# A change to a kernel

A Trainium2 kernel in raw Bass. Each change is traced through the code before it is run; then its result is given, and at the end why.

## The inputs

From the reference program:

~~~python
kernel_name = 'mk_seq_preln_d1_jaxref_r4_37a244'
_drawn_inputs = setup_inputs
def setup_inputs(seed: int=0):
    np.random.seed(seed)
    _w = jnp.asarray
    def _L0_attn_setup():
        import jax, jax.numpy as jnp
        import numpy as np
        EPS = 1e-06
        def _feature_map(x):
            return jax.nn.elu(x) + 1.0
        key = jax.random.key(seed)
        ks = jax.random.split(key, 4)
        B, L, C = (4, 2048, 256)
        s = 1.0 / np.sqrt(C)
        x = jax.random.normal(ks[0], (B, L, C), dtype=jnp.float32)
        Wq = jax.random.normal(ks[1], (C, C), dtype=jnp.float32) * s
        Wk = jax.random.normal(ks[2], (C, C), dtype=jnp.float32) * s
        Wv = jax.random.normal(ks[3], (C, C), dtype=jnp.float32) * s
        bq = jnp.zeros((C,), jnp.float32)
        bk = jnp.zeros((C,), jnp.float32)
        bv = jnp.zeros((C,), jnp.float32)
        return {'x': x, 'Wq': Wq, 'bq': bq, 'Wk': Wk, 'bk': bk, 'Wv': Wv, 'bv': bv}
    _L0_attn_in = _L0_attn_setup()
    def _L0_ffn_setup():
        import jax, jax.numpy as jnp
        import numpy as np
        D_MODEL = 256
        NUM_EXPERTS = 8
        HIDDEN = 1024
        TOP_K = 2
        key = jax.random.key(seed)
        ks = jax.random.split(key, 6)
        x = jax.random.normal(ks[0], (2, 256, D_MODEL), dtype=jnp.float32)
        gate_w = jax.random.normal(ks[1], (NUM_EXPERTS, D_MODEL), dtype=jnp.float32) * (1.0 / np.sqrt(D_MODEL))
        w1 = jax.random.normal(ks[2], (NUM_EXPERTS, HIDDEN, D_MODEL), dtype=jnp.float32) * (1.0 / np.sqrt(D_MODEL))
        b1 = jax.random.normal(ks[3], (NUM_EXPERTS, HIDDEN), dtype=jnp.float32) * 0.01
        w2 = jax.random.normal(ks[4], (NUM_EXPERTS, D_MODEL, HIDDEN), dtype=jnp.float32) * (1.0 / np.sqrt(HIDDEN))
        b2 = jax.random.normal(ks[5], (NUM_EXPERTS, D_MODEL), dtype=jnp.float32) * 0.01
        return {'x': x, 'gate_w': gate_w, 'w1': w1, 'b1': b1, 'w2': w2, 'b2': b2}
    _L0_ffn_in = _L0_ffn_setup()
    _d = {'L0_attn_x': _L0_attn_in['x'], 'L0_attn_Wq': _L0_attn_in['Wq'], 'L0_attn_bq': _L0_attn_in['bq'], 'L0_attn_Wk': _L0_attn_in['Wk'], 'L0_attn_bk': _L0_attn_in['bk'], 'L0_attn_Wv': _L0_attn_in['Wv'], 'L0_attn_bv': _L0_attn_in['bv'], 'L0_ffn_gate_w': _L0_ffn_in['gate_w'], 'L0_ffn_w1': _L0_ffn_in['w1'], 'L0_ffn_b1': _L0_ffn_in['b1'], 'L0_ffn_w2': _L0_ffn_in['w2'], 'L0_ffn_b2': _L0_ffn_in['b2']}
    _x0 = _d['L0_attn_x']
    _d['L0_attn_x'] = jax.random.normal(jax.random.fold_in(jax.random.key(seed), 1), (1, 4096, 256), dtype=_x0.dtype)
    del _x0
    return _d
def setup_inputs(seed=0):
    import zlib
    import numpy as np
    out = dict(_drawn_inputs(seed))
    spreads = {'L0_attn_bq': (0.0, 0.8), 'L0_attn_bk': (0.0, 0.8), 'L0_attn_bv': (0.0, 0.1)}
    factors = {'L0_attn_Wq': 2.801, 'L0_ffn_b1': 8.0, 'L0_ffn_b2': 8.0}
    for name, (base, spread) in spreads.items():
        noise = np.random.default_rng([zlib.crc32(name.encode()), seed]).standard_normal(out[name].shape)
        drawn = base * np.exp(spread * noise) if base else spread * noise
        out[name] = jnp.asarray(drawn.astype(out[name].dtype))
    for name, factor in factors.items():
        out[name] = (out[name] * factor).astype(out[name].dtype)
    return out
~~~

## The kernel

This version passes the check below. Parts that the changes do not touch are left out, as marked.

~~~python
from contextlib import ExitStack
import concourse.bass as bass
from concourse import mybir
ALU = mybir.AluOpType
ACT = mybir.ActivationFunctionType
AX = mybir.AxisListType
F32 = mybir.dt.float32
F16 = mybir.dt.float16
I32 = mybir.dt.int32
RMAX = bass.bass_isa.ReduceOp.max
P = 128
GT = 4
LN_EPS = 1e-5
ATT_EPS = 1e-6
ZBOUND = 16.0
ZSCALE = 1024.0
TOP = 2.0 ** 14
TINY = 1e-12
def dyn(i, n=1):
    return bass.DynSlice(i, n)
def early(number, count):
    return isinstance(number, int) and number < count
def staged(eng, n, steps, turn=2, alike=None):
    alike = alike or n
    lags = max(lag for _, lag in steps)
    def slot(i, u, number=None):
        for f, lag in steps:
            if number is None or lag <= number < n + lag:
                back = -((u - lag) // turn)
                f(i - back if back else i, (u - lag) % turn)
    for k in range(4):
        slot(k // turn, k % turn, k)
    with eng.Fori(4 // turn, alike // turn) as i:
        for u in range(turn):
            slot(i, u)
    for k in range(alike // turn * turn, n + lags):
        slot(k // turn, k % turn, k)
def attention_moe(nc, x, wq, bq, wk, bk, wv, bv, gate_w, w1, b1, w2, b2, out):
    T, C = x.shape
    E = gate_w.shape[2]
    HC = b1.shape[2]
    CC = C // P
    NH = 8
    D = C // NH
    HB = P // D
    NG = T // (GT * P)
    TS = 2 * P
    PAIRS, SINGLES = 2 * T // TS, E
    NT = PAIRS + SINGLES
    CAP = T + P
    ROW = C + 16
    COMB, TOK = C, C + E
    assert PAIRS % 4 == 0
    RING = 4
    VW = D + 1
    NHC = HB * VW
    PIECE = HC * C
    assert 2 * E == 2 * NG and NG % 2 == 0
    scratch = nc.dram_tensor("rows_by_expert", [E * CAP + TS, ROW], I32, kind="Internal").ap()
    qt_dram = nc.dram_tensor("q_transposed", [NG, P, CC * GT * P], F32, kind="Internal").ap()
    x_v = x.rearrange("(g p j) c -> g p (j c)", p=P, j=GT)
    out_v = out.rearrange("(g p j) c -> g p (j c)", p=P, j=GT)
    with ExitStack() as ctx:
        def sb(name, shape, dt=F32, scope=ctx):
            return scope.enter_context(nc.sbuf_tensor(name, shape, dt))
        def sem(name):
            return ctx.enter_context(nc.semaphore(name))
        ps = ctx.enter_context(nc.psum_tensor("ps", [P, 8, 512], F32))
# ... lines 69 to 111 left out
        qt = sb("qt_ring", [P, 2, CC, GT * P], scope=s12)
# ... lines 113 to 133 left out
        qrelu = sb("qrelu", [P, CC, GT * P], scope=s1)
# ... lines 135 to 152 left out
        past = [sb(f"past{k}", [1, n, E + 2], scope=s12) for k, n in enumerate((PAIRS, SINGLES))]
# ... lines 154 to 167 left out
        names = """consts kv_ones pad_out spare_out b2_in
            stats1 aggr1 rstd1 z1 zt_psum zt_sb q_psum q_act q_done kv_psum kv_biased k_act k_done kv_sum
            kvbd wabs wabs_all wscale_s wscale whi wlo
            num_psum dens rdens att x2_done stats2 aggr2 rstd2 z2_done z2t_psum z2t_sb row_data
            logit_psum gate_steps gap_exp rank_psum placed pl_steps
            h_steps h_scales b1_all tab_steps tab_p tab_s tables pads_out
            l1_psum hx_done hi_done lo_done l2_psum yu_done yv_done y_done added""".split()
        s = {n: sem(n) for n in names}
        (consts, kv_ones, pad_out, spare_out, b2_in,
         stats1, aggr1, rstd1, z1, zt_psum, zt_sb, q_psum, q_act, q_done, kv_psum, kv_biased, k_act,
         k_done, kv_sum, kvbd, wabs, wabs_all, wscale_s, wscale, whi, wlo,
         num_psum, dens, rdens, att, x2_done, stats2, aggr2, rstd2, z2_done, z2t_psum, z2t_sb,
         row_data, logit_psum, gate_steps, gap_exp, rank_psum, placed, pl_steps,
         h_steps, h_scales, b1_all, tab_steps, tab_p, tab_s, tables, pads_out,
         l1_psum, hx_done, hi_done, lo_done, l2_psum, yu_done, yv_done, y_done, added) = (s[n] for n in names)
        params_in = sem("params_in")
        x_in = [sem("x_in0"), sem("x_in1")]
        w_in = [sem("w_in0"), sem("w_in1")]
        qt_out = [sem("qt_out0"), sem("qt_out1")]
        qt_in = [sem("qt_in0"), sem("qt_in1")]
        x2_out = [sem("x2_out0"), sem("x2_out1")]
        scattered = [sem("scattered0"), sem("scattered1")]
        rows_in = [sem(f"rows_in{u}") for u in range(RING)]
        zhi, zlo, zin_psum, zin_sb, meta_done = (sem(n) for n in ("zhi", "zlo", "zin_psum", "zin_sb", "meta_done"))
        NPARAM = 8
        NCONST = 9
        pool_go, dve_go = sem("pool_go"), sem("dve_go")
        RSTEPS = 12
        GS, GAP_AT = 19, 11
        ctx.enter_context(nc.allow_low_precision(reason="row numbers, summed in float32 into int32, are exact"))
        def halves(j):
            return 1 if isinstance(j, int) and j >= PAIRS else 2
        def granules(j):
            return PAIRS + j if isinstance(j, int) and j >= PAIRS else 2 * j
        held = {}
        def expert_of(eng, name, j):
            if not (isinstance(j, int) and j >= PAIRS):
                return eng.value_load(tile_exp[0:1, dyn(j)], min_val=0, max_val=E - 1)
            if (name, j) not in held:
                held[name, j] = eng.value_load(tile_exp[0:1, dyn(j)], min_val=0, max_val=E - 1)
            return held[name, j]
        block = ctx.enter_context(nc.Block())
        @block.sync
        def _(sp):
            def load_w(i, kind):
                src = (w1 if kind == 0 else w2)[dyn(i)].rearrange("a p n -> p (a n)")
                sp.dma_start(stage[:, kind], src).then_inc(w_in[kind], 16)
# ... lines 215 to 227 left out
            sp.dma_start(scratch[E * CAP:E * CAP + TS].rearrange("(p s) r -> p s r", p=P),
                         pad[:].unsqueeze(1).broadcast_to([P, TS // P, ROW])).then_inc(spare_out, 16)
            def load_x(i, u):
                if not early(i, 1):
                    sp.wait_ge(z1, GT * (2 * i + u - 1))
                    sp.dma_start(xr[:, u].rearrange("p j c -> p (j c)"),
                                 x_v[dyn(2 * i + u)].rearrange("a p n -> p (a n)")).then_inc(x_in[u], 16)
            H2 = NG // 2
            def load2(i, u):
# ... lines 237 to 244 left out
                if not early(i, 1):
                    sp.wait_ge(num_psum, GT * (g - 1))
                sp.dma_start(qt[:, u].rearrange("p c n -> p (c n)"),
                             qt_dram[dyn(g)].rearrange("a p n -> p (a n)")).then_inc(qt_in[u], 16)
            def store_q(i, u):
                if isinstance(i, int) and 2 * i + u == NG - 1:
                    load2(0, 0)
                sp.wait_ge(q_done, CC * (2 * i + u + 1))
                sp.dma_start(qt_dram[dyn(2 * i + u)].rearrange("a p n -> p (a n)"),
                             qt[:, u].rearrange("p c n -> p (c n)")).then_inc(qt_out[u], 16)
            def load_w1(i, u):
                if not early(i, 1):
                    sp.wait_ge(wlo, 2 * i + u - 1)
                    load_w(i, u)
            staged(sp, NG, [(load_x, 0), (store_q, 3), (load_w1, 1)])
            def load_w2(i, u):
                sp.wait_ge(wlo, NG + 2 * i + u - 1)
                load_w(i + H2, u)
            def store_x2(i, u):
                sp.wait_ge(x2_done, 2 * i + u + 1)
                sp.dma_start(out_v[dyn(2 * i + u)].rearrange("a p n -> p (a n)"),
                             x2[:, u].rearrange("p j c -> p (j c)")).then_inc(x2_out[u], 16)
            staged(sp, NG, [(lambda i, u: None if early(2 * i + u, 1) else load2(i, u), 0),
                            (store_x2, 2), (load_w2, 1)])
            sp.wait_ge(tab_steps, 1)
# ... lines 270 to 277 left out
            def load_rows(i, u):
# ... lines 279 to 287 left out
                H = halves(j)
# ... lines 289 to 292 left out
        def _(pool):
# ... lines 294 to 297 left out
            g.memset(kv[:].rearrange("p j h w -> p (j h) w")[:, :, D:VW], 1.0).then_inc(kv_ones, 1)
            pool.wait_ge(consts, 3)
            g.affine_select(out=ident[:], in_=ident[:], compare_op=ALU.not_equal, fill=1.0, base=0,
                            pattern=[[-1, P]], channel_multiplier=1).then_inc(consts, 1)
# ... lines 302 to 307 left out
            g.iota(tok_ids[:], pattern=[[GT * P, NG], [1, GT]], base=0, channel_multiplier=GT).then_inc(pad_out, 1)
            def all_max(n, u):
                pool.wait_ge(wabs, n + 1)
                if not early(n, 2):
                    pool.wait_ge(wscale, n - 1)
                pool.sem_inc(pool_go, 1)
                g.partition_all_reduce(amr[:, u:u + 1], am[:, u:u + 1], P, RMAX).then_inc(wabs_all, 1)
            def low_half(e, n, kind):
                pool.wait_ge(whi, 2 * (n + 1))
                if kind == 0:
                    hi, lo = w1s[:, dyn(e), 0].rearrange("p a m n -> p (a m n)"), w1s[:, dyn(e), 1].rearrange("p a m n -> p (a m n)")
                    g.tensor_tensor(lo, stage[:, 0], hi, ALU.subtract).then_inc(wlo, 1)
                else:
                    hi = w2s[:, dyn(e), :, 0].rearrange("p a h c -> p (a h) c")
                    lo = w2s[:, dyn(e), :, 1].rearrange("p a h c -> p (a h) c")
                    g.tensor_tensor(lo, stage[:, 1].rearrange("p (h c) -> p h c", h=HC), hi,
                                    ALU.subtract).then_inc(wlo, 1)
            staged(pool, NG, [(lambda i, u: all_max(2 * i + u, u), 0), (lambda i, u: low_half(i, 2 * i + u, u), 1)])
            pool.wait_ge(h_steps, 1)
            g.partition_all_reduce(b1maxr[:], b1max[:], P, RMAX).then_inc(b1_all, 1)
            def scatter(i, u):
                n = 2 * i + u
                pool.wait_ge(placed, n + 1)
                pool.wait_ge(row_data, 2 * (n + 1))
                pool.sem_inc(pool_go, 1)
                for j in range(GT):
                    for k in range(2):
                        g.indirect_dma_start(
                            out=scratch, out_offset=bass.IndirectOffsetOnAxis(ap=idx[:, u, k, j:j + 1], axis=0),
                            in_=rows[:, u, j], in_offset=None).then_inc(scattered[u], 16)
            def low_and_scatter(i, u):
                last = isinstance(i, int) and 2 * i + u == NG - 1
                if last:
                    scatter(i, u)
                low_half(i + NG // 2, NG + 2 * i + u, u)
                if not last:
                    scatter(i, u)
            staged(pool, NG, [(lambda i, u: all_max(NG + 2 * i + u, u), 0), (low_and_scatter, 1)])
            for u in range(2):
                pool.wait_ge(x2_out[u], 8 * NG)
            def add_rows(i, u):
                j = RING * i + u
                for h in range(halves(j)):
                    n = granules(j) + h
                    pool.wait_ge(y_done, n + 1)
                    if not early(n, 1):
                        pool.wait_ge(added, 16 * n)
                    pool.sem_inc(pool_go, 1)
                    g.indirect_dma_start(
                        out=out, out_offset=bass.IndirectOffsetOnAxis(ap=meta[:, u, h, E:E + 1], axis=0),
                        in_=y[:, u % 2, h], in_offset=None, bounds_check=T - 1, oob_is_err=False,
                        compute_op=ALU.add).then_inc(added, 16)
            staged(pool, NT, [(add_rows, 0)], turn=RING, alike=PAIRS)
            pool.wait_ge(added, 16 * granules(NT))
        @block.scalar
        def _(act):
            a = nc.scalar
            def scale_piece(e, n, kind):
                act.wait_ge(wscale, n + 1)
                a.activation(stage[:, kind], stage[:, kind], ACT.Copy, scale=wsc[:, kind:kind + 1]).then_inc(whi, 1)
            def round_piece(e, n, kind):
                act.wait_ge(whi, 2 * n + 1)
                if kind == 0:
                    a.activation(w1s[:, dyn(e), 0].rearrange("p a m n -> p (a m n)"), stage[:, 0], ACT.Copy).then_inc(whi, 1)
                else:
                    a.activation(w2s[:, dyn(e), :, 0].rearrange("p a h c -> p (a h) c"),
                                 stage[:, 1].rearrange("p (h c) -> p h c", h=HC), ACT.Copy).then_inc(whi, 1)
            def zt_copy(i, u):
                g = 2 * i + u
                act.wait_ge(zt_psum, g + 1)
                if not early(i, 1):
                    act.wait_ge(kv_sum, GT * (g - 1))
                a.activation(zT[:, u], ps[:, 0:CC], ACT.Copy).then_inc(zt_sb, 1)
            def k_tile(i, u, j):
                n = GT * (2 * i + u) + j
                act.wait_ge(kv_biased, n + 1)
                if not early(n, 2):
                    act.wait_ge(k_done, n - 1)
                kin = kv[:, j, 0:NH, 0:D]
                a.activation(kexp[:, j % 2].rearrange("p (h d) -> p h d", h=NH), kin, ACT.Exp).then_inc(k_act, 1)
                if not early(n, GT):
                    act.wait_ge(kv_sum, n - GT + 1)
                a.activation(kf[:, j].rearrange("p (h d) -> p h d", h=NH), kin, ACT.Relu).then_inc(k_act, 1)
            def q_chunk(i, u, f):
                g = 2 * i + u
                if f == 0 and not early(i, 1):
                    act.wait_ge(qt_out[u], 16 * i)
                act.wait_ge(q_psum, CC * g + f + 1)
                a.activation(qt[:, u, f], ps[:, 6 + f], ACT.Exp, bias=bq_sb[:, f:f + 1]).then_inc(q_act, 1)
                if not early(g, 1):
                    act.wait_ge(q_done, CC * (g - 1) + f + 1)
                a.activation(qrelu[:, f], ps[:, 6 + f], ACT.Relu, bias=bq_sb[:, f:f + 1]).then_inc(q_act, 1)
            def kq_side(i, u):
                k_tile(i, u, 0)
                k_tile(i, u, 1)
                scale_piece(i, 2 * i + u, u)
                k_tile(i, u, 2)
                round_piece(i, 2 * i + u, u)
                k_tile(i, u, 3)
                q_chunk(i, u, 0)
# ... lines 408 to 411 left out
            def normalise2(i, u):
                g = 2 * i + u
                act.wait_ge(rstd2, (RSTEPS + 1) * (g + 1))
                if not early(i, 1):
                    act.wait_ge(scattered[u], 16 * 2 * GT * i)
                for j in range(GT):
                    a.activation(rows[:, u, j, 0:C].bitcast(F32), x2[:, u, j], ACT.Identity,
                                 bias=shift[:, j:j + 1], scale=rstd[:, j:j + 1]).then_inc(z2_done, 1)
            def z2t_copy(i, u):
                g = 2 * i + u
                act.wait_ge(z2t_psum, g + 1)
                if not early(i, 1):
                    act.wait_ge(logit_psum, g - 1)
                a.activation(zT[:, u], ps[:, 0:CC], ACT.Copy).then_inc(z2t_sb, 1)
            def gap(i, u):
                act.wait_ge(gate_steps, GS * (2 * i + u) + GAP_AT)
                a.activation(wts[:, 1], wts[:, 0], ACT.Exp, scale=1.0 / ZSCALE).then_inc(gap_exp, 1)
            staged(act, NG, [(normalise2, 0), (z2t_copy, 0), (lambda i, u: scale_piece(i + NG // 2, NG + 2 * i + u, u), 0),
                             (lambda i, u: round_piece(i + NG // 2, NG + 2 * i + u, u), 0), (gap, 0)])
            def hi_part(i, u):
                j = RING * i + u
                W = halves(j) * P
                for k in range(4):
                    act.wait_ge(hx_done, 4 * j + k + 1)
                    if k == 0 and not early(j, 2):
                        act.wait_ge(l2_psum, j - 1)
                    a.activation(hhi[:, u % 2, 2 * k:2 * k + 2, 0:W], hx[:, k, :, 0:W], ACT.Relu).then_inc(hi_done, 1)
            def zin_copy(i, u):
                j = RING * i + u
                W = halves(j) * P
                act.wait_ge(zin_psum, j + 1)
                if not early(j, 2):
                    act.wait_ge(l1_psum, 4 * (j - 1))
                a.activation(zin[:, u % 2, :, 0:W],
                             ps[:, 6 + u % 2].bitcast(F16).rearrange("p (c n) -> p c n", n=TS)[:, :, 0:W],
                             ACT.Copy).then_inc(zin_sb, 1)
            def split_hi(i, u):
                j = RING * i + u
                H = halves(j)
                act.wait_ge(rows_in[u], 16 * (i + 1))
                if not early(j, 2):
                    act.wait_ge(zin_psum, j - 1)
                a.activation(zsplit[:, u % 2, 0:H, 0:C], rin[:, u, 0:H, 0:C].bitcast(F32), ACT.Copy).then_inc(zhi, 1)
            def meta_copy(i, u):
                j = RING * i + u
                H = halves(j)
                act.wait_ge(rows_in[u], 16 * (i + 1))
                if not early(i, 1):
                    act.wait_ge(added, 16 * granules(j - RING + 1))
                a.activation(meta[:, u, 0:H, E:E + 1], rin[:, u, 0:H, TOK:TOK + 1], ACT.Copy).then_inc(meta_done, 1)
                a.activation(meta[:, u, 0:H, 0:E].bitcast(F32), rin[:, u, 0:H, COMB:COMB + E].bitcast(F32),
                             ACT.Copy).then_inc(meta_done, 1)
            def weigh(i, u):
                j = RING * i + u
                e = expert_of(act, "act", j)
                act.wait_ge(meta_done, 2 * (j + 1))
                if not early(j, 2):
                    act.wait_ge(added, 16 * granules(j - 1))
                for h in range(halves(j)):
                    act.wait_ge(yv_done, granules(j) + h + 1)
                    a.activation(y[:, u % 2, h], yv[:, h], ACT.Copy,
                                 scale=meta[:, u, h].bitcast(F32)[:, dyn(e)]).then_inc(y_done, 1)
# ... lines 474 to 479 left out
        def _(dve):
            v = nc.vector
            def chain(semaphore, base, on=True):
                count = [0]
                def step(op, *args):
                    if on:
                        if count[0]:
                            dve.wait_ge(semaphore, base + count[0])
                        op(*args).then_inc(semaphore, 1)
                        count[0] += 1
                return step, count
# ... lines 491 to 495 left out
            def w_abs(n, kind, i):
                dve.wait_ge(w_in[kind], 16 * (i + 1))
                if not early(n, 2):
                    dve.wait_ge(wabs_all, n - 1)
                v.tensor_reduce(am[:, kind:kind + 1], stage[:, kind], AX.X, ALU.max,
                                apply_absolute_value=True).then_inc(wabs, 1)
            def w_scale(w, e, n, kind, k):
                top = wmax[:, dyn(e), kind]
                col = slice(kind, kind + 1)
                if k == 0:
                    dve.wait_ge(wabs_all, n + 1)
                    w(v.tensor_scalar, top, amr[:, col], TINY, None, ALU.max)
                elif k == 1:
                    w(v.tensor_scalar, wt[:, col].bitcast(I32), top.bitcast(I32), 23, 23,
                      ALU.logical_shift_right, ALU.logical_shift_left)
                elif k == 2:
                    w(v.tensor_scalar, winv[:, dyn(e), kind], wt[:, col], 1.0 / TOP, None, ALU.mult)
                elif k == 3:
                    w(v.tensor_scalar, am[:, col], wt[:, col], 1.0 / TOP, None, ALU.mult)
                else:
                    dve.wait_ge(wscale_s, 4 * (n + 1))
                    if not early(n, 2):
                        dve.wait_ge(whi, 2 * (n - 1))
                    v.reciprocal(wsc[:, col], am[:, col]).then_inc(wscale, 1)
            def statistics(src, j, done):
                v.bn_stats(st[:, j], src[:, j]).then_inc(done, 1)
            def aggregates(n, stats, done):
                dve.wait_ge(stats, GT * (n + 1))
                dve.sem_inc(dve_go, 1)
                for j in range(GT):
                    v.bn_aggr(mv[:, j], st[:, j]).then_inc(done, 1)
            def root(r, k, scale):
                if k == 0:
                    r(v.tensor_scalar, ve[:], mv[:, :, 1], LN_EPS, 1.0 / scale ** 2, ALU.add, ALU.mult)
                elif k == 1:
                    r(v.tensor_scalar, half[:], ve[:].bitcast(I32), 1, None, ALU.logical_shift_right)
                elif k == 2:
                    r(v.tensor_scalar, rstd[:].bitcast(I32), half[:], -1.0, float(0x5F3759DF), ALU.mult, ALU.add)
                elif k % 3 == 0:
                    r(v.tensor_tensor, nt[:, 0], rstd[:], ve[:], ALU.mult)
                elif k % 3 == 1:
                    r(v.scalar_tensor_tensor, nt[:, 1], nt[:, 0], -0.5, rstd[:], ALU.mult, ALU.mult)
                else:
                    r(v.scalar_tensor_tensor, rstd[:], nt[:, 1], 1.5, rstd[:], ALU.add, ALU.mult)
            def normalise(dst, src, j, done):
                v.tensor_scalar(dst[:, j], src[:, j], mv[:, j, 0:1], rstd[:, j:j + 1],
                                ALU.subtract, ALU.mult).then_inc(done, 1)
            def slot1(i, u, norm=True, kv_on=True, q_on=True):
                g = 2 * i + u
                ib, ub = (i, 0) if u else (i - 1, 1)
                b = g - 1
                r, _ = chain(rstd1, RSTEPS * g, norm)
                w, _ = chain(wscale_s, 4 * b, kv_on)
                def bias(j):
                    if kv_on:
                        n = GT * b + j
                        dve.wait_ge(kv_psum, n + 1)
                        if not early(b, 1):
                            dve.wait_ge(kv_sum, n - GT + 1)
                        v.tensor_tensor(kv[:, j, :, 0:D], ps[:, 4 + j % 2].rearrange("p (h d) -> p h d", d=D),
                                        bkv_sb[:], ALU.add).then_inc(kv_biased, 1)
                def k_fin(j):
                    if kv_on:
                        dve.wait_ge(k_act, 2 * (GT * b + j + 1))
                        v.scalar_tensor_tensor(kf[:, j], kexp[:, j % 2], 1.0, kf[:, j],
                                               ALU.min, ALU.add).then_inc(k_done, 1)
                def q_fin(group, par, f):
                    dve.wait_ge(q_act, 2 * (CC * group + f + 1))
                    v.scalar_tensor_tensor(qt[:, par, f], qt[:, par, f], 1.0, qrelu[:, f],
                                           ALU.min, ALU.add).then_inc(q_done, 1)
                if norm:
                    dve.wait_ge(x_in[u], 16 * (i + 1))
                    for j in range(GT):
                        statistics(xr[:, u], j, stats1)
                    if not early(g, 1):
                        dve.wait_ge(z1, GT * g)
                    aggregates(g, stats1, aggr1)
                bias(0)
                if q_on:
                    q_fin(g - 2, u, 1)
                if norm:
                    dve.wait_ge(aggr1, GT * (g + 1))
                for k in range(4):
                    root(r, k, 1.0)
                    if kv_on:
                        w_scale(w, ib, b, ub, k)
                bias(1)
                k_fin(0)
                if kv_on:
                    w_scale(w, ib, b, ub, 4)
                for k in range(4, 7):
                    root(r, k, 1.0)
                bias(2)
                k_fin(1)
                for k in range(7, RSTEPS):
                    root(r, k, 1.0)
                if norm:
                    dve.wait_ge(rstd1, RSTEPS * (g + 1))
                    if not early(g, 1):
                        dve.wait_ge(zt_psum, g)
                    normalise(z, xr[:, u], 0, z1)
                    normalise(z, xr[:, u], 1, z1)
                bias(3)
                k_fin(2)
                if norm:
                    normalise(z, xr[:, u], 2, z1)
                    normalise(z, xr[:, u], 3, z1)
                k_fin(3)
                if norm:
                    w_abs(g, u, i)
                if kv_on:
                    q_fin(b, ub, 0)
            v.memset(ends[:], 0.0)
            v.memset(origin[:], float(E * CAP))
            v.tensor_copy(ident16[:], ident[:])
            v.tensor_copy(rev[:], rev_i[:])
            v.tensor_copy(base[:], base_i[:])
            v.tensor_copy(start_row[:], base_i[:])
            v.tensor_copy(tile_no[:], tiles_i[:])
            v.tensor_scalar(low[:], low_i[:], 0, None, ALU.is_ge)
            slot1(0, 0, kv_on=False, q_on=False)
            dve.wait_ge(params_in, 16 * NPARAM)
            dve.wait_ge(kv_ones, 2)
            v.tensor_reduce(b1max[:], b1_sb[:], AX.X, ALU.max, apply_absolute_value=True).then_inc(h_steps, 1)
            for k in range(1, 4):
                slot1(k // 2, k % 2, q_on=k > 1)
            with dve.Fori(2, NG // 2) as i:
                slot1(i, 0)
                slot1(i, 1)
            slot1(NG // 2, 0, norm=False)
            slot1(NG // 2, 1, norm=False, kv_on=False)
            dve.wait_ge(kv_sum, GT * NG)
            for f in range(CC):
                for h in range(HB):
                    v.tensor_copy(kv_bd[h * D:(h + 1) * D, f, h * VW:(h + 1) * VW],
                                  ps[h * D:(h + 1) * D, 2 + f, h * VW:(h + 1) * VW]).then_inc(kvbd, 1)
            dve.wait_ge(q_done, CC * NG)
            for kind in range(2):
                v.memset(past[kind][:], 0.0)
            v.memset(msum[:].bitcast(I32), 0).then_inc(kv_ones, 1)
            v.memset(rows[:, :, :, TOK + 1:ROW].rearrange("p b j w -> p (b j) w"), 0).then_inc(kv_ones, 1)
            dve.wait_ge(kv_ones, 4)
            def wide(ap):
                return ap.unsqueeze(2).broadcast_to([P, GT, E])
            def slot2(i, u, attend=True, gate=True):
                g = 2 * i + u
                ib, ub = (i, 0) if u else (i - 1, 1)
                b = g - 1
                r, _ = chain(rstd2, (RSTEPS + 1) * g, attend)
# ... lines 645 to 649 left out
                def divide(j):
                    if attend:
                        v.tensor_tensor(x2[:, u, j].rearrange("p (h d) -> p h d", d=D), nd[:, j, :, 0:D],
                                        rden[:, j].unsqueeze(2).broadcast_to([P, NH, D]), ALU.mult).then_inc(att, 1)
                if attend:
                    if not early(g, 1):
                        dve.wait_ge(att, GT * g)
                    dve.wait_ge(num_psum, GT * (g + 1))
                    v.tensor_scalar(den[:], nd[:, :, :, D], ATT_EPS, None, ALU.add).then_inc(dens, 1)
                    dve.wait_ge(dens, g + 1)
                    v.reciprocal(rden[:], den[:]).then_inc(rdens, 1)
# ... lines 661 to 665 left out
                if attend:
                    dve.wait_ge(att, GT * (g + 1))
                    dve.wait_ge(x_in[u], 16 * (NG // 2 + i + 1))
                    v.tensor_tensor(x2[:, u], x2[:, u], xr[:, u], ALU.add).then_inc(x2_done, 1)
                if attend:
                    w_abs(NG + g, u, NG // 2 + i)
# ... lines 672 to 674 left out
                if gate:
                    dve.wait_ge(logit_psum, b + 1)
                    v.tensor_copy(rows[:, ub, :, TOK], tok_ids[:, dyn(b)].rearrange("p a j -> p (a j)")).then_inc(row_data, 1)
                c(v.tensor_reduce, mx[:, 0], lg, AX.X, ALU.max)
                if attend:
# ... lines 680 to 730 left out
                v.tensor_tensor(rows[:, ub].bitcast(F32)[:, :, COMB:COMB + E], cb[:, 0], cb[:, 1],
                                ALU.add).then_inc(row_data, 1)
                c(v.tensor_tensor, base[:], base[:], ranks[:, GT], ALU.add)
                assert count[0] == GS
                v.tensor_tensor(pos2[:], chosen[:], pos[:].unsqueeze(1).broadcast_to([P, 2, GT, E]),
                                ALU.mult).then_inc(pl_steps, 1)
                if not early(ib, 1):
                    dve.wait_ge(scattered[ub], 16 * 2 * GT * ib)
                dve.wait_ge(pl_steps, b + 1)
                v.tensor_reduce(idx[:, ub], pos2[:], AX.X, ALU.add).then_inc(placed, 1)
                dve.wait_ge(gate_steps, GS * (b + 1))
            for k in range(4):
                slot2(k // 2, k % 2, gate=k > 0)
            with dve.Fori(2, NG // 2) as i:
                slot2(i, 0)
                slot2(i, 1)
            dve.wait_ge(b1_all, 1)
            dve.wait_ge(wscale, 2 * NG)
            step, _ = chain(h_scales, 0)
            step(v.scalar_tensor_tensor, htmp[:, 0], wmax[:, :, 0], float(C) ** 0.5 * ZBOUND, b1maxr[:], ALU.mult, ALU.add)
            step(v.tensor_scalar, htmp[:, 1].bitcast(I32), htmp[:, 0].bitcast(I32), 23, 23,
                                 ALU.logical_shift_right, ALU.logical_shift_left)
            step(v.tensor_scalar, hinv[:], htmp[:, 1], 1.0 / TOP, None, ALU.mult)
            step(v.reciprocal, hscale[:], hinv[:])
            step(v.scalar_tensor_tensor, l1_scale[:], hscale[:], 1.0 / ZSCALE, winv[:, :, 0], ALU.mult, ALU.mult)
            step(v.tensor_tensor, y_scale[:], hinv[:], winv[:, :, 1], ALU.mult)
            step(v.tensor_tensor, b1s[:], b1_sb[:], hscale[:].unsqueeze(2).broadcast_to([P, E, HC]), ALU.mult)
            slot2(NG // 2, 0, attend=False)
            step, count = chain(tab_steps, 0)
            step(v.tensor_copy, pad_row[:], base[0:1])
# ... lines 761 to 802 left out
            def y_part(i, u, h, e):
                j = RING * i + u
                n = granules(j) + h
                if h == 0:
                    dve.wait_ge(l2_psum, j + 1)
                if not early(j, 1):
                    dve.wait_ge(y_done, granules(j - 1) + h + 1)
                v.scalar_tensor_tensor(yu[:, h], ps[:, 4 + h, 0:C], y_scale[:, dyn(e)],
                                       b2_sb[:, dyn(e)].rearrange("p a c -> p (a c)"), ALU.mult, ALU.add).then_inc(yu_done, 1)
                dve.wait_ge(yu_done, n + 1)
                v.scalar_tensor_tensor(yv[:, h], ps[:, 4 + h, C:2 * C], y_scale[:, dyn(e)], yu[:, h],
                                       ALU.mult, ALU.add).then_inc(yv_done, 1)
            def hidden(i, u):
                j = RING * i + u
                W = halves(j) * P
                e = expert_of(dve, "dve", j)
                def scaled(k):
                    dve.wait_ge(l1_psum, 4 * j + k + 1)
                    if not early(j, 1):
                        dve.wait_ge(lo_done, 4 * (j - 1) + k + 1)
                    v.scalar_tensor_tensor(
                        hx[:, k, :, 0:W], ps[:, k].rearrange("p (h n) -> p h n", h=2)[:, :, 0:W], l1_scale[:, dyn(e)],
                        b1s[:, dyn(e), 2 * k:2 * k + 2].rearrange("p a h -> p (a h)").unsqueeze(2).broadcast_to([P, 2, W]),
                        ALU.mult, ALU.add).then_inc(hx_done, 1)
                def lo_part(k):
                    dve.wait_ge(hi_done, 4 * j + k + 1)
                    v.scalar_tensor_tensor(hlo[:, u % 2, 2 * k:2 * k + 2, 0:W], hx[:, k, :, 0:W], 0.0,
                                           hhi[:, u % 2, 2 * k:2 * k + 2, 0:W], ALU.max, ALU.subtract).then_inc(lo_done, 1)
# ... lines 831 to 840 left out
            def split_lo(i, u):
                j = RING * i + u
                H = halves(j)
                dve.wait_ge(zhi, j + 1)
                v.tensor_tensor(zsplit[:, u % 2, 0:H, C:2 * C], rin[:, u, 0:H, 0:C].bitcast(F32),
                                zsplit[:, u % 2, 0:H, 0:C], ALU.subtract).then_inc(zlo, 1)
            def result(i, u):
                e = expert_of(dve, "dve", RING * i + u)
                if early(RING * i + u, 1):
                    dve.wait_ge(b2_in, 16)
                for h in range(halves(RING * i + u)):
                    y_part(i, u, h, e)
# ... lines 853 to 862 left out
        def _(pe):
            t = nc.tensor
            pe.wait_ge(consts, NCONST)
            def keep_warm(rhs, bank, number):
                for _ in range(number):
                    t.matmul(ps[:, bank, 0:rhs.shape[-1]], tri[:], rhs, start=True, stop=True)
            with pe.Fori(0, 8):
                keep_warm(ones[:], 7, 8)
            def turn(src, i, u, ready, psum_read, done):
                g = 2 * i + u
                pe.wait_ge(ready, GT * (g + 1))
                if not early(g, 1):
                    pe.wait_ge(psum_read, g)
                for c in range(CC):
                    for j in range(GT):
                        ins = t.transpose(ps[:, c, j * P:(j + 1) * P], src[:, j, c * P:(c + 1) * P], ident[:])
                ins.then_inc(done, 1)
            def project(i, u, part):
                g = 2 * i + u
                if early(g, 1):
                    pe.wait_ge(params_in, 16 * NPARAM)
                if part == 0:
                    pe.wait_ge(zt_sb, g + 1)
                head = early(g, 1)
                tail = isinstance(g, int) and g == NG - 1
                def proj(j):
                    n = GT * g + j
                    if not early(n, 2):
                        pe.wait_ge(kv_biased, n - 1)
                    for c in range(CC):
                        ins = t.matmul(ps[:, 4 + j % 2], zT[:, u, c, j * P:(j + 1) * P],
                                       wkv_sb[:, c].rearrange("p k n -> p (k n)"), start=(c == 0), stop=(c == CC - 1))
                    ins.then_inc(kv_psum, 1)
                def add_kv(j):
                    pe.wait_ge(k_done, GT * g + j + 1)
                    for f in range(CC):
                        ins = t.matmul(ps[:, 2 + f, 0:NHC], kf[:, j, f * P:(f + 1) * P],
                                       kv[:, j, NH + f * HB:NH + (f + 1) * HB].rearrange("p h w -> p (h w)"),
                                       start=(head and j == 0), stop=(tail and j == GT - 1))
                    ins.then_inc(kv_sum, 1)
                def q_chunk(f):
                    if not head:
                        pe.wait_ge(q_act, 2 * (CC * (g - 1) + f + 1))
                    for c in range(CC):
                        ins = t.matmul(ps[:, 6 + f], wq_sb[:, c, f * P:(f + 1) * P], zT[:, u, c],
                                       start=(c == 0), stop=(c == CC - 1))
                    ins.then_inc(q_psum, 1)
                if part == 0:
                    proj(0)
                    proj(1)
                    proj(2)
                    add_kv(0)
                    proj(3)
                    add_kv(1)
                    q_chunk(0)
                    add_kv(2)
                else:
                    add_kv(3)
                    q_chunk(1)
            staged(pe, NG, [(lambda i, u: project(i, u, 0), 1), (lambda i, u: turn(z, i, u, z1, zt_sb, zt_psum), 0),
                            (lambda i, u: project(i, u, 1), 1)])
            pe.wait_ge(kvbd, CC * HB)
            def numerators(i, u):
                g = 2 * i + u
                pe.wait_ge(qt_in[u], 16 * (i + 1))
                for j in range(GT):
                    if not early(g, 1):
                        pe.wait_ge(att, GT * (g - 1) + j + 1)
                    for f in range(CC):
                        ins = t.matmul(ps[:, 4 + j, f * NHC:(f + 1) * NHC], qt[:, u, f, j * P:(j + 1) * P],
                                       kv_bd[:, f], start=True, stop=True)
                    ins.then_inc(num_psum, 1)
            def logits(i, u):
                g = 2 * i + u
                pe.wait_ge(z2t_sb, g + 1)
                if not early(g, 1):
                    pe.wait_ge(gate_steps, GS * (g - 1) + 6)
                for j in range(GT):
                    for c in range(CC):
                        ins = t.matmul(ps[:, 2, j * E:(j + 1) * E], zT[:, u, c, j * P:(j + 1) * P], gw_sb[:, c],
                                       start=(c == 0), stop=(c == CC - 1))
                ins.then_inc(logit_psum, 1)
            def rank(i, u):
                g = 2 * i + u
                pe.wait_ge(gate_steps, GS * g + GAP_AT + 2)
                t.matmul(ps[:, 3, 0:(GT + 1) * E], tri[:], msum[:].rearrange("p j e -> p (j e)"), start=True, stop=False)
                for j in range(GT):
                    ins = t.matmul(ps[:, 3, (j + 1) * E:(GT + 1) * E].rearrange("p (k e) -> p k e", e=E), ones[:],
                                   msum[:, j].unsqueeze(1).broadcast_to([P, GT - j, E]),
                                   start=False, stop=(j == GT - 1))
                ins.then_inc(rank_psum, 1)
            staged(pe, NG, [(lambda i, u: turn(rows[:, u].bitcast(F32), i, u, z2_done, z2t_sb, z2t_psum), 2), (logits, 2),
                            (numerators, 0), (rank, 2)])
            pe.wait_ge(tables, 1)
            for j in range(PAIRS, NT):
                expert_of(pe, "pe", j)
            keep_warm(w1s[:, 0, 0, 0:4].rearrange("p m n -> p (m n)"), 7, 9)
            def layer1(i, u):
                j = RING * i + u
                W = halves(j) * P
                e = expert_of(pe, "pe", j)
                if early(j, 1):
                    pe.wait_ge(wlo, 2 * NG)
                pe.wait_ge(zin_sb, j + 1)
                for k in range(4):
                    if not early(j, 1):
                        pe.wait_ge(hx_done, 4 * (j - 1) + k + 1)
                    for h in range(2):
                        n = 0
# ... lines 972 to 979 left out
            def layer2(i, u):
                j = RING * i + u
                e = expert_of(pe, "pe", j)
                if not early(j, 1):
                    pe.wait_ge(yv_done, granules(j))
                for c in range(HC):
                    if c % 2 == 0:
                        pe.wait_ge(lo_done, 4 * j + c // 2 + 1)
                    both = w2s[:, dyn(e), c].rearrange("p a k n -> p (a k n)")
                    high = w2s[:, dyn(e), c, 0].rearrange("p a n -> p (a n)")
# ... lines 990 to 995 left out
            def turn_rows(i, u):
                pe.wait_ge(zlo, RING * i + u + 1)
                j = RING * i + u
                if not early(j, 2):
                    pe.wait_ge(zin_sb, RING * i + u - 1)
                for c in range(2 * CC):
                    for h in range(halves(j)):
                        ins = t.transpose(ps[:, 6 + u % 2].bitcast(F16)[:, c * TS + h * P:c * TS + (h + 1) * P],
                                          zsplit[:, u % 2, h, c * P:(c + 1) * P], ident16[:])
                ins.then_inc(zin_psum, 1)
            staged(pe, NT, [(layer1, 1), (turn_rows, 0), (layer2, 2)], turn=RING, alike=PAIRS)
def kernel(**inputs):
# ... lines 1008 to 1012 left out
    B, L, C = a["L0_attn_x"].shape
    E, HID, _ = a["L0_ffn_w1"].shape
    cc, hc = C // 128, HID // 128
    def rows_first(w):
        return w.reshape(cc, 128, -1).transpose(1, 0, 2)
# ... lines 1018 to 1030 left out
    args = [nc.dram_tensor(k, v.shape, _mybir.dt.from_np(v.dtype), kind="ExternalInput").ap()
            for k, v in arrays.items()]
    out = nc.dram_tensor("out", (B * L, C), _mybir.dt.float32, kind="ExternalOutput").ap()
# ... lines 1034 to 1037 left out
~~~

## The check

Each version is built for the chip and then run in the instruction-level simulator with its race detector on. The run must end, and the outputs must be finite and agree with the reference within bounds. A version can fail by a data race, a semaphore race, a deadlock, NaN or inf, wrong values, a read of memory that it has not written, or a refusal by the build. The simulator fills memory that was never written with NaN and refuses most reads of bytes that still belong to an earlier tile.

## Change 1, to the kernel above

~~~diff
--- before.py
+++ after.py
@@ -181,6 +181,7 @@
          h_steps, h_scales, b1_all, tab_steps, tab_p, tab_s, tables, pads_out,
          l1_psum, hx_done, hi_done, lo_done, l2_psum, yu_done, yv_done, y_done, added) = (s[n] for n in names)
         params_in = sem("params_in")
+        q_min = sem("q_min")
         x_in = [sem("x_in0"), sem("x_in1")]
         w_in = [sem("w_in0"), sem("w_in1")]
         qt_out = [sem("qt_out0"), sem("qt_out1")]
@@ -322,7 +323,15 @@
                     lo = w2s[:, dyn(e), :, 1].rearrange("p a h c -> p (a h) c")
                     g.tensor_tensor(lo, stage[:, 1].rearrange("p (h c) -> p h c", h=HC), hi,
                                     ALU.subtract).then_inc(wlo, 1)
-            staged(pool, NG, [(lambda i, u: all_max(2 * i + u, u), 0), (lambda i, u: low_half(i, 2 * i + u, u), 1)])
+            def q_fin(i, u):
+                for f in range(CC):
+                    pool.wait_ge(q_act, 2 * (CC * (2 * i + u) + f + 1))
+                    g.tensor_scalar(qt[:, u, f], qt[:, u, f], 1.0, None, ALU.min).then_inc(q_min, 1)
+                for f in range(CC):
+                    pool.wait_ge(q_min, CC * (2 * i + u) + f + 1)
+                    g.tensor_tensor(qt[:, u, f], qt[:, u, f], qrelu[:, f], ALU.add).then_inc(q_done, 1)
+            staged(pool, NG, [(lambda i, u: low_half(i, 2 * i + u, u), 1), (lambda i, u: all_max(2 * i + u, u), 0),
+                              (q_fin, 1)])
             pool.wait_ge(h_steps, 1)
             g.partition_all_reduce(b1maxr[:], b1max[:], P, RMAX).then_inc(b1_all, 1)
             def scatter(i, u):
@@ -540,7 +549,7 @@
             def normalise(dst, src, j, done):
                 v.tensor_scalar(dst[:, j], src[:, j], mv[:, j, 0:1], rstd[:, j:j + 1],
                                 ALU.subtract, ALU.mult).then_inc(done, 1)
-            def slot1(i, u, norm=True, kv_on=True, q_on=True):
+            def slot1(i, u, norm=True, kv_on=True):
                 g = 2 * i + u
                 ib, ub = (i, 0) if u else (i - 1, 1)
                 b = g - 1
@@ -559,10 +568,6 @@
                         dve.wait_ge(k_act, 2 * (GT * b + j + 1))
                         v.scalar_tensor_tensor(kf[:, j], kexp[:, j % 2], 1.0, kf[:, j],
                                                ALU.min, ALU.add).then_inc(k_done, 1)
-                def q_fin(group, par, f):
-                    dve.wait_ge(q_act, 2 * (CC * group + f + 1))
-                    v.scalar_tensor_tensor(qt[:, par, f], qt[:, par, f], 1.0, qrelu[:, f],
-                                           ALU.min, ALU.add).then_inc(q_done, 1)
                 if norm:
                     dve.wait_ge(x_in[u], 16 * (i + 1))
                     for j in range(GT):
@@ -571,16 +576,14 @@
                         dve.wait_ge(z1, GT * g)
                     aggregates(g, stats1, aggr1)
                 bias(0)
-                if q_on:
-                    q_fin(g - 2, u, 1)
                 if norm:
                     dve.wait_ge(aggr1, GT * (g + 1))
                 for k in range(4):
                     root(r, k, 1.0)
                     if kv_on:
                         w_scale(w, ib, b, ub, k)
+                k_fin(0)
                 bias(1)
-                k_fin(0)
                 if kv_on:
                     w_scale(w, ib, b, ub, 4)
                 for k in range(4, 7):
@@ -603,8 +606,6 @@
                 k_fin(3)
                 if norm:
                     w_abs(g, u, i)
-                if kv_on:
-                    q_fin(b, ub, 0)
             v.memset(ends[:], 0.0)
             v.memset(origin[:], float(E * CAP))
             v.tensor_copy(ident16[:], ident[:])
@@ -613,25 +614,21 @@
             v.tensor_copy(start_row[:], base_i[:])
             v.tensor_copy(tile_no[:], tiles_i[:])
             v.tensor_scalar(low[:], low_i[:], 0, None, ALU.is_ge)
-            slot1(0, 0, kv_on=False, q_on=False)
+            slot1(0, 0, kv_on=False)
             dve.wait_ge(params_in, 16 * NPARAM)
             dve.wait_ge(kv_ones, 2)
             v.tensor_reduce(b1max[:], b1_sb[:], AX.X, ALU.max, apply_absolute_value=True).then_inc(h_steps, 1)
             for k in range(1, 4):
-                slot1(k // 2, k % 2, q_on=k > 1)
+                slot1(k // 2, k % 2)
             with dve.Fori(2, NG // 2) as i:
                 slot1(i, 0)
                 slot1(i, 1)
             slot1(NG // 2, 0, norm=False)
-            slot1(NG // 2, 1, norm=False, kv_on=False)
             dve.wait_ge(kv_sum, GT * NG)
             for f in range(CC):
                 for h in range(HB):
                     v.tensor_copy(kv_bd[h * D:(h + 1) * D, f, h * VW:(h + 1) * VW],
                                   ps[h * D:(h + 1) * D, 2 + f, h * VW:(h + 1) * VW]).then_inc(kvbd, 1)
-            dve.wait_ge(q_done, CC * NG)
-            for kind in range(2):
-                v.memset(past[kind][:], 0.0)
             v.memset(msum[:].bitcast(I32), 0).then_inc(kv_ones, 1)
             v.memset(rows[:, :, :, TOK + 1:ROW].rearrange("p b j w -> p (b j) w"), 0).then_inc(kv_ones, 1)
             dve.wait_ge(kv_ones, 4)
@@ -744,6 +741,9 @@
             with dve.Fori(2, NG // 2) as i:
                 slot2(i, 0)
                 slot2(i, 1)
+            dve.wait_ge(q_done, CC * NG)
+            for kind in range(2):
+                v.memset(past[kind][:], 0.0)
             dve.wait_ge(b1_all, 1)
             dve.wait_ge(wscale, 2 * NG)
             step, _ = chain(h_scales, 0)
~~~

### Trace

1. Hunks in order.
 - A semaphore `q_min` is added.
 - Pool gains `q_fin(i, u)`: `tensor_scalar` min on `qt[:, u, f]` with inc `q_min`, then `tensor_tensor` add of `qrelu[:, f]` with inc `q_done`. The staged list becomes `low_half` lag 1, `all_max` lag 0, `q_fin` lag 1.
 - `slot1` loses the `q_on` parameter.
 - `slot1` loses its own `q_fin`, with its `dve.wait_ge(q_act, ...)`.
 - The call for group `g - 2`, `f = 1` goes; `k_fin(0)` moves ahead of `bias(1)`.
 - The call `q_fin(b, ub, 0)` goes.
 - The start calls drop `q_on`; `slot1(NG // 2, 1, norm=False, kv_on=False)` goes; the `q_done` wait and the `past` memsets leave the spot before the `msum` and `rows` memsets.
 - That wait and the `past` memsets reappear after the `slot2` loop.

2. Constants: T = 4096, C = 256, so NG = 8, CC = 2, GT = 4, D = 32, HB = 4, NHC = 132. `q_done` ends at 16, `q_act` at 32, `kv_sum` at 32, `kvbd` at 8.

3. `q_min` counts. Group 0: the mins give 1 and 2, and the adds wait for 1 and 2. Group 3 waits for 7 and 8, group 7 for 15 and 16. Only Pool increments it, once per min. Each add waits for the min of its own chunk, and both touch the same partitions. Closed by `pool.wait_ge(q_min, CC * (2 * i + u) + f + 1)`.

4. Operands: `qt` and `qrelu` are float32 SBUF tiles of [128, 512] per chunk. GpSimd is allowed SBUF; no PSUM operand enters. `tensor_scalar` takes an immediate 1.0 with min, an ordinary elementwise form.

5. Who writes `qt` and `qrelu` before Pool reads? ACT's `q_chunk` increments `q_act` twice per chunk. For group 0, `f = 0` Pool waits for 2 and `f = 1` for 4; for group 7, 30 and 32. The adds follow both mins in the Pool program, so `qrelu` is complete too. ACT overwrites `qrelu[:, f]` only after `q_done >= CC * (g - 1) + f + 1`, which is the add of the previous group. The `qt` slot is rewritten after `qt_out[u]`, and `store_q` waits for `q_done >= CC * (g + 1)`. This part is ordered.

6. Can the new Pool order deadlock? Slot k runs `low_half(k-1)`, `all_max(k)`, `q_fin(k-1)`. At k = 1, `low_half(0)` needs `whi` 2, so ACT needs `wscale` 1, which DVE gives in `slot1` for group 1 after `wabs_all` 1. That is `all_max(0)`, run in slot 0. `all_max(1)` needs `wabs` 2 at the end of the same DVE slot, after `k_fin(3)`; k tiles 0 to 3 of group 0 precede `q_chunk(0)` in `kq_side`. ACT's q work for group 1 needs `q_done` of group 0, from Pool slot 1, and DVE's slot for group 1 does not wait on it. A middle trip, k = 5, has the same shape. The tail slot k = 8 runs `low_half(7)` and `q_fin(7)`, so `q_done` reaches 16. ACT's staged list is left out, but no cycle shows in the printed lines.

7. `k_fin(0)` before `bias(1)`: it waits for `k_act >= 2 * (GT * b + 1)`. ACT's `k_tile` 0 needs `kv_biased` n + 1, given by `bias(0)`, `k_done` n - 1 from the previous group, and `kv_sum` of the previous group. None of these needs `bias(1)`. No stall from the swap.

8. The removed `slot1(NG // 2, 1, norm=False, kv_on=False)` had one live action: `q_fin(7, 1, 1)`. Pool's `q_fin(7)` replaces its arithmetic. Its wait was `q_act >= 2 * (CC * 7 + 2)` = 32, ahead of the `kv_bd` copies in the DVE program. So formerly `kvbd` = 8 also told PE that ACT had finished reading every q result in PSUM. Does anything now carry that fact?

9. After the change DVE waits only for `kv_sum >= 32` before the copies. PE's last `project` part 1 is `add_kv(3)`, which brings `kv_sum` to 32, and after it `q_chunk(1)`, which writes `ps[:, 7]`. ACT then reads bank 7 twice: `a.activation(qt[:, u, f], ps[:, 6 + f], ACT.Exp...)` and the Relu into `qrelu`. It reads bank 6 the same way for `f = 0`, after `k_tile(3)`. `kv_sum` = 32 requires `k_done` = 32, and so `k_tile(3)`, but neither q chunk.

10. PE goes on: `pe.wait_ge(kvbd, CC * HB)`, then `numerators(0, 0)`. It waits for `qt_in[0] >= 16`; the `att` wait is skipped because `early(g, 1)` holds. It writes `ps[:, 4 + j, ...]`, j = 0 to 3, so banks 4, 5, 6 and 7. Banks 6 and 7 are the ones ACT reads for group 7. PE has no wait for `q_act` = 30 or 32 in this stretch; its last `q_act` wait is 28, in `q_chunk(1)` of group 7, which is group 6's chunk.

11. Does `qt_in[0]` supply the order? `load2(0, 0)` is issued in `store_q` for group 7, ahead of `sp.wait_ge(q_done, 16)`. The last `q_done` wait on SP before it is 14, group 6's. Part of `load2` is left out; its place before the 16 wait and the slot 0 it refills give no printed link to ACT's group 7 reads.

12. Is time enough to separate them? After `q_psum` = 16, ACT needs an Exp and a Relu over 512 columns; that Relu also waits for group 6's second `q_done`, now made by Pool. The Trainium skill's GPSIMD page puts two-input elementwise work there at about half the Vector engine's rate, and Pool runs four such operations per group behind `low_half` and `all_max`. PE may meanwhile enter the numerators once the eight small copies end. The PSUM page says a TensorE write and a ScalarE read on one bank and quadrant at once raise a collision, with no arbitration. Nothing orders the two accesses.

13. A second place: the `msum` and `rows` memsets no longer follow `q_done` 16, while Pool may still read `qrelu`, a phase-1 tile in `s1`. Whether they share bytes depends on allocation lines left out; open. The `past` memsets keep their wait. Their first use among the printed lines is not visible, so that move stays unjudged.

14. Weighing: counts, legality and progress hold. The `q_act` waits lost with `q_fin` leave ACT's reads of banks 6 and 7 for group 7 unordered against PE's first numerators, independent of any allocation. Possible reuse of `qrelu` bytes adds to the same kind of fault. The forecast is a data race in PSUM, reported at the turn from phase 1 to phase 2.

Verdict before the run: it fails with a data race (chance of passing: 10 in 100).

### Result

The version failed with a data race.

~~~text
PsumBankConflict: PSUM bank conflict (core 0): PE WRITE(ps) and the earlier Activation READ(ps) both use PSUM bank 6, partitions 0-31, and nothing orders them: the earlier instruction is Activation instruction #119 and engine PE is only synchronized with Activation instructions through #117.
Prior Instruction I-1599 : ACT Activation wait:S[q_done]>=13 out=[dt.float32@qrelu_set:[[1024, 128], [1, 512]]] in=[dt.float32@ps_set+3072:[[4096, 128], [1, 512]], dt.float32@bq_sb_set:[[2, 128], [1, 1]], 1, 0] func=ActivationFunctionType.Relu  update:S[q_act]++1
Current Instruction I-5893 :  PE Matmult out=[dt.float32@ps_set+3072:[[4096, 128], [1, 132]]] in=[dt.float32@kv_blockdiag_set:[[264, 128], [1, 132]], dt.float32@qt_ring_set+256:[[2048, 128], [1, 128]]] start_tensor_calc=True stop_tensor_calc=True tile_size=(128, 128) tile_position=(0, 0) 
~~~

## Trying a fix

Steps 8 to 11 found this fault: Activation instruction #119, the Relu waiting for `q_done` 13, is group 7's `f = 0` read of bank 6. PE's write is the third numerator; its order reaches only #117. Ending phase 1 on `q_done` 16 also covers step 13's `qrelu`.

~~~diff
--- before.py
+++ after.py
@@ -626,4 +626,5 @@
             slot1(NG // 2, 0, norm=False)
             dve.wait_ge(kv_sum, GT * NG)
+            dve.wait_ge(q_done, CC * NG)
             for f in range(CC):
                 for h in range(HB):
@@ -742,5 +743,4 @@
                 slot2(i, 0)
                 slot2(i, 1)
-            dve.wait_ge(q_done, CC * NG)
             for kind in range(2):
                 v.memset(past[kind][:], 0.0)
~~~

`q_done` 16 follows Pool's waits for `q_act` 30 and 32, so `kvbd` 8 again tells PE that both reads of banks 6 and 7 ended; the `rows` memset then also follows Pool's last `qrelu` read. Pool's `q_fin(7)` needs `whi` 16, whose scale DVE gave in `slot1(NG // 2, 0)`, so no cycle appears. The late `past` memsets and left-out lines remain the risk, a small one beside a closed order. Chance of passing: 85 in 100.

The patched version passed the check.

The run confirms that `q_done` 16 ahead of the `kv_bd` copies restores the missing order; it was not run on a chip. The patch cures the fault but orders more than the banks need: `q_act` 32 would suffice. The copies and first numerators can no longer overlap Pool's last `q_fin`, and the moved `q_done` wait is undone. The late `past` memsets and `k_fin(0)` swap were not tested alone, and sharing of `qrelu` bytes rests on left-out lines.

## Why change 1 failed

The deciding rule is on the Trainium skill's PSUM page: a TensorE write and a ScalarE read of one bank and quadrant must be ordered. Before the change, DVE's `q_act` waits in `q_fin`, 30 in `slot1(NG // 2, 0)` and 32 in the final `slot1`, preceded the copies that increment `kvbd`. A chip is exposed too: overlap raises `PSUM_COLLISION` and mostly gives the reader wrong data. The version of change 1 itself was not run on a chip.

The trace in hindsight. The forecast before the first run was right; steps 8 to 10 decided it, with the exact pair of accesses.
Step 12 is false in "Pool runs four such operations per group": after two-input work, the count is two `tensor_tensor`; the other two are one-input `tensor_scalar`.
Step 9 is false in "DVE waits only for `kv_sum >= 32`": `slot1(NG // 2, 0)` still waits for `k_act` 64, among others, which precedes both q chunks, so the gap stays.
Step 11 leaned on the partly hidden `load2`; the message settles that it gives no order. Step 6's ACT list was left out; the pass shows no deadlock in the patched version.
Step 13's doubt about `qrelu` bytes stays open: the patched version puts the `q_done` wait ahead of those memsets, so its pass does not show whether they share bytes.

To carry over. When work moves from one engine to another, list each wait that goes with it and every semaphore the old engine increments afterwards; a handover of memory, here of PSUM banks, may have rested on that wait through a third engine.
